# A change to a kernel

A Trainium2 kernel in Tile for eight cores. Each change is traced through the code before it is run; then its result is given, and at the end why.

## The inputs

From the reference program:

~~~python
kernel_name = 'mk_xattn_ffn_d1_seqx_r4_90013c'
~~~

The reference program's inputs, by name, type and shape, before any split over the cores:

~~~text
x: bfloat16 [4, 512, 512]
fside_BxS2xS2_0: bfloat16 [4, 512, 512]
ctx_1024: bfloat16 [4, 512, 256]
L0_ffn_gate_w: bfloat16 [8, 512]
L0_ffn_w1: bfloat16 [8, 512, 2048]
L0_ffn_b1: bfloat16 [8, 2048]
L0_ffn_w2: bfloat16 [8, 2048, 512]
L0_ffn_b2: bfloat16 [8, 512]
~~~

## The kernel

This version passes the check below. Lines that stand in the diff are not repeated here, as marked.

~~~python
import concourse.bass as bass
import concourse.tile as tile
from concourse import mybir
# ... lines 4 to 20 stand in the diff
        "fside_BxS2xS2_0": (("core_a", "core_b"), None, None),
        "ctx_1024": (("core_a", "core_b"), None, None),
    }
def kernel(tc, ins, outs):
    nc = tc.nc
    x, guw, dw_in = ins["x"], ins["fside_BxS2xS2_0"], ins["ctx_1024"]
    gate_w, w1, b1, w2, b2 = (ins["L0_ffn_" + n] for n in ("gate_w", "w1", "b1", "w2", "b2"))
# ... lines 28 to 284 stand in the diff
                    PE.matmul(xsp[:, c:c + 1], xn2[:, t, c * 128:(c + 1) * 128], ones[:, 0:1], start=(t == 0), stop=(t == 1))
            xs = T([128, 4], F32, "xs")
            V.tensor_copy(xs[:], xsp[:])
            lp = P([1, 8], F32, "lp")
            for c in range(4):
                PE.matmul(lp[:], xs[:, c:c + 1], gTf[:, c, :], start=(c == 0), stop=(c == 3))
# ... lines 291 to 339 stand in the diff
            for k in range(2):
                V.tensor_tensor(df[:, :, k], ls[:, :, k], mx[:], ALU.subtract)
            ex = T([128, 2, 2], F32, "ex")
            S.activation(ex[:], df[:], ACTF.Exp)
            sm = T([128, 2], F32, "sm")
            V.tensor_tensor(sm[:], ex[:, :, 0], ex[:, :, 1], ALU.add)
            V.reciprocal(sm[:], sm[:])
            rw = T([128, 2, 2], F32, "rw")
            for k in range(2):
# ... lines 349 to 365 stand in the diff
                    p0 = logical_to_physical_core_id(base, arm.node_id_4)
# ... lines 367 to 379 stand in the diff
~~~

## The check

Each version is built for the chip and then run in the instruction-level simulator with its race detector on. The run must end, and the outputs must be finite and agree with the reference within bounds. A version can fail by a data race, a semaphore race, a deadlock, NaN or inf, wrong values, a read of memory that it has not written, or a refusal by the build. The simulator fills memory that was never written with NaN and refuses most reads of bytes that still belong to an earlier tile. Tile gives a tile its slot at its first write; tiles of one tag take their slots in the order in which the code first writes them, while other ready work may be reordered; a deadlock over slots is found when the kernel is built. The race detector takes semaphore waits and drains, with what follows from them, as order. Queue order serves between TensorE's matmuls and transposes, except in the row-tile case below; on another engine it does not order a compute instruction's write after an earlier compute instruction's read, whatever the distance. It also counts as data races, when nothing orders them, two engines on one PSUM bank and 32-partition quadrant, reads included; two matmuls from different row tiles of one tiling mode into one bank and quadrant; and two Pool instructions in which different Q7 cores both read or both write the same 16 partitions, the cores being counted from each operand's start partition. A wait on an engine's compute instruction covers its earlier compute instructions. Most reads of SBUF or PSUM bytes last written under another tensor's name are refused, padding included.

## Change 1, to the kernel above

~~~diff
--- before.py
+++ after.py
@@ -4,17 +4,19 @@
 from concourse.libnrt import CoreAddress, get_dma_mask_from_physical
 from concourse.libnrt_rust import logical_to_physical_core_id
 BF = mybir.dt.bfloat16
+F16 = mybir.dt.float16
 F32 = mybir.dt.float32
 U32 = mybir.dt.uint32
 U16 = mybir.dt.uint16
 ALU = mybir.AluOpType
 ACTF = mybir.ActivationFunctionType
 AX = mybir.AxisListType
-MAGIC = 12582912.0
+RND = 1536.0
 EPS = 1e-6
 LN_EPS = 1e-5
 QMAX = 127.0
 GROUPS = [list(range(8))]
+PRE = 512
 def input_shard_spec():
     return {
         "x": (("core_a", "core_b"), None, None),
@@ -28,257 +30,340 @@
     out = outs[0]
     out_rows = out[:, :, :].rearrange("b s d -> (b s) d")
     V, S, G, PE = nc.vector, nc.scalar, nc.gpsimd, nc.tensor
-    with tc.sbuf_pool(name="sb", bufs=1) as sb, tc.psum_pool(name="ps", bufs=8) as pp:
+    with tc.sbuf_pool(name="sb", bufs=1) as sb, tc.psum_pool(name="ps", bufs=6) as pp, \
+            tc.psum_pool(name="pq", bufs=1) as pq:
         def T(shape, dt, name):
             return sb.tile(shape, dt, name=name)
         def P(shape, dt, name):
             return pp.tile(shape, dt, name=name, tag="ps")
         ident = T([128, 128], BF, "ident")
-        identf = T([128, 128], F32, "identf")
+        identh = T([128, 128], F16, "identh")
         ones = T([128, 128], BF, "ones")
         xt = T([128, 4, 512], BF, "xt")
         w = T([128, 4, 512], BF, "w")
         dw = T([128, 4, 256], BF, "dw")
         gw = T([8, 512], BF, "gw")
         b1r = T([128, 128], BF, "b1r")
-        pid = nc.sync.partition_id()
-        half = pid % 2
-        nc.sync.dma_start(
-            out=xt[:, 0:2, :], in_=x[0, bass.ds(half * 256, 256), :].rearrange("(t p) d -> p t d", p=128))
-        nc.sync.dma_start(
-            out=xt[:, 2:4, :], in_=x[0, bass.ds(256 - half * 256, 256), :].rearrange("(t p) d -> p t d", p=128))
-        nc.scalar.dma_start(out=w[:], in_=guw[0].rearrange("(t p) d -> p t d", p=128))
-        nc.scalar.dma_start(out=dw[:], in_=dw_in[0].rearrange("(t p) d -> p t d", p=128))
-        nc.sync.dma_start(out=gw[:], in_=gate_w[:, :])
-        nc.sync.dma_start(out=b1r[:], in_=b1[:, :].rearrange("e (t p) -> (e t) p", p=128))
-        G.memset(identf[:], 0.0)
-        G.affine_select(out=identf[:], in_=identf[:], compare_op=ALU.not_equal, fill=1.0, base=0,
-                        pattern=[[-1, 128]], channel_multiplier=1)
-        V.tensor_copy(ident[:], identf[:])
-        V.memset(ones[:], 1.0)
+        w1p = T([128, 8, 4, PRE], BF, "w1p")
         gat = [T([128, 8, 512], BF, f"gat{t}") for t in range(2)]
-        for t in range(2):
-            G.memset(gat[t][:], 0.0)
-        amall = T([16, 128], F32, "amall")
+        amall = T([128, 8, 2], F32, "amall")
         lgall = T([1, 8, 8], F32, "lgall")
-        bpair = nc.vector.partition_id() // 2
-        with tc.collective(replica_groups=GROUPS, sems=4, shared_outs=[amall[:], lgall[:], gat[0][:], gat[1][:]]) as cc:
-            def absmax_w(src, nt, width, name):
-                ab = T([128, nt, width], BF, name + "_ab")
-                V.tensor_scalar(ab[:].bitcast(U16), src[:].bitcast(U16), 0x7FFF, None, ALU.bitwise_and)
-                m2 = T([128, 2, width], BF, name + "_m2")
-                V.tensor_tensor(m2[:], ab[:, 0:2, :], ab[:, 2:4, :], ALU.max)
-                m1 = T([128, width], BF, name + "_m1")
-                V.tensor_tensor(m1[:], m2[:, 0, :], m2[:, 1, :], ALU.max)
-                nch = width // 128
-                ps = P([128, nch, 128], BF, name + "_ps")
-                for c in range(nch):
-                    PE.transpose(ps[:, c, :], m1[:, c * 128:(c + 1) * 128], ident[:])
-                am = T([128, nch], F32, name + "_am")
-                V.tensor_reduce(am[:], ps[:], AX.X, ALU.max)
-                return am
-            def transposed(src, nt, width, name):
-                nch = width // 128
-                dst = T([128, nch, nt * 128], BF, name)
-                for c in range(nch):
-                    ps = P([128, nt * 128], BF, name + f"_ps{c}")
-                    for t in range(nt):
-                        PE.transpose(ps[:, t * 128:(t + 1) * 128], src[:, t, c * 128:(c + 1) * 128], ident[:])
-                    S.copy(dst[:, c, :], ps[:])
-                return dst
-            def layernorm(src, nt, name, dst):
-                st = T([128, nt, 6], F32, name + "_st")
-                mv = T([128, nt, 2], F32, name + "_mv")
-                for t in range(nt):
-                    V.bn_stats(st[:, t, :], src[:, t, :])
-                    V.bn_aggr(mv[:, t, :], st[:, t, :])
-                sd = T([128, nt], F32, name + "_sd")
-                S.activation(sd[:], mv[:, :, 1], ACTF.Sqrt, bias=epsb[:])
-                rs = T([128, nt], F32, name + "_rs")
-                V.reciprocal(rs[:], sd[:])
-                for t in range(nt):
-                    V.tensor_scalar(dst[:, t, :], src[:, t, :], mv[:, t, 0:1], rs[:, t:t + 1], ALU.subtract, ALU.mult)
-            epsb = T([128, 1], F32, "epsb")
+        epsb = T([128, 1], F32, "epsb")
+        dum = T([128, 1], F32, "dum")
+        def dummy(func):
+            S.activation(dum[:], epsb[:], func)
+        with tc.collective(replica_groups=GROUPS, sems=5, shared_outs=[amall[:], lgall[:], gat[0][:], gat[1][:]]) as cc, \
+                tc.manual_schedule():
+            xr = x[0].rearrange("(t p) d -> p t d", p=128)
+            wr = guw[0].rearrange("(t p) d -> p t d", p=128)
+            for t in range(2):
+                nc.sync.dma_start(out=xt[:, t, :], in_=xr[:, t, :])
+                nc.scalar.dma_start(out=xt[:, t + 2, :], in_=xr[:, t + 2, :])
+            nc.sync.dma_start(out=w[:, 0:2, :], in_=wr[:, 0:2, :])
+            nc.scalar.dma_start(out=w[:, 2:4, :], in_=wr[:, 2:4, :])
+            nc.sync.dma_start(out=dw[:], in_=dw_in[0].rearrange("(t p) d -> p t d", p=128))
+            nc.sync.dma_start(out=gw[:], in_=gate_w[:, :])
+            nc.sync.dma_start(out=b1r[:], in_=b1[:, :].rearrange("e (t p) -> (e t) p", p=128))
+            for e in range(8):
+                nc.sync.dma_start(out=w1p[:, e, :, :], in_=w1[e, :, 0:PRE].rearrange("(c p) f -> p c f", p=128))
             V.memset(epsb[:], LN_EPS)
-            magb = T([128, 1], F32, "magb")
-            V.memset(magb[:], MAGIC)
+            dummy(ACTF.Sqrt)
+            G.memset(ident[:], 0.0)
+            G.affine_select(out=ident[:], in_=ident[:], compare_op=ALU.not_equal, fill=1.0, base=0,
+                            pattern=[[-1, 128]], channel_multiplier=1)
+            G.tensor_copy(identh[:], ident[:])
+            V.memset(ones[:], 1.0)
+            for t in range(2):
+                G.memset(gat[t][:, 0:1, :], 0.0)
+            ahalf = nc.scalar.partition_id() % 2
+            vpid = nc.vector.partition_id()
+            vhalf, bpair = vpid % 2, vpid // 2
             xn = T([128, 4, 512], BF, "xn")
-            layernorm(xt, 4, "ln1", xn)
-            ax = absmax_w(xn, 4, 512, "xam")
-            aw = absmax_w(w, 4, 512, "wam")
-            adw = absmax_w(dw, 4, 256, "dwam")
-            wT = transposed(w, 4, 512, "wT")
-            xnT = transposed(xn, 2, 512, "xnT")
-            dwT = transposed(dw, 4, 256, "dwT")
-            def recip_floor(a, n, name):
-                r = T([128, n], F32, name)
-                V.tensor_scalar(r[:], a[:], EPS, None, ALU.max)
-                V.reciprocal(r[:], r[:])
-                return r
-            raw = recip_floor(aw, 4, "raw")
-            radw = recip_floor(adw, 2, "radw")
+            st = T([128, 4, 6], F32, "st")
+            mv = T([128, 4, 2], F32, "mv")
+            sd = T([128, 4], F32, "sd")
+            rs = T([128, 4], F32, "rs")
+            nb = T([128, 2], F32, "nb")
+            ptx = pq.tile([128, 4, 4, 128], BF, name="ptx", tag="pq")
+            xnT = T([128, 2, 4, 128], BF, "xnT")
+            amx = T([128, 2, 4], F32, "amx")
+            def xtrans(t):
+                for c in range(4):
+                    PE.transpose(ptx[:, t, c, :], xn[:, t, c * 128:(c + 1) * 128], ident[:])
+            for t in (0, 2):
+                V.bn_stats(st[:, t, :], xt[:, t, :])
+            for t in (0, 2):
+                V.bn_aggr(mv[:, t, :], st[:, t, :])
+            S.activation(sd[:, 0:4:2], mv[:, 0:4:2, 1], ACTF.Sqrt, bias=epsb[:])
+            V.bn_stats(st[:, 1, :], xt[:, 1, :])
+            V.reciprocal(rs[:, 0:4:2], sd[:, 0:4:2])
+            V.bn_stats(st[:, 3, :], xt[:, 3, :])
+            V.scalar_tensor_tensor(nb[:], mv[:, 0:4:2, 0], -1.0, rs[:, 0:4:2], ALU.mult, ALU.mult)
+            for t in (1, 3):
+                V.bn_aggr(mv[:, t, :], st[:, t, :])
+            S.activation(xn[:, 0, :], xt[:, 0, :], ACTF.Identity, bias=nb[:, 0:1], scale=rs[:, 0:1])
+            S.activation(sd[:, 1:4:2], mv[:, 1:4:2, 1], ACTF.Sqrt, bias=epsb[:])
+            S.activation(xn[:, 2, :], xt[:, 2, :], ACTF.Identity, bias=nb[:, 1:2], scale=rs[:, 2:3])
+            wT = T([128, 4, 512], BF, "wT")
+            def wtrans(src, dst, c, nm):
+                ps = P([128, 512], BF, nm)
+                for t in range(4):
+                    PE.transpose(ps[:, t * 128:(t + 1) * 128], src[:, t, c * 128:(c + 1) * 128], ident[:])
+                S.copy(dst[:, c, :], ps[:])
+            wab = T([128, 4, 512], BF, "wab")
+            V.tensor_scalar(wab[:, 0:2, :].bitcast(U16), w[:, 0:2, :].bitcast(U16), 0x7FFF, None, ALU.bitwise_and)
+            V.reciprocal(rs[:, 1:4:2], sd[:, 1:4:2])
+            V.tensor_scalar(wab[:, 2:4, :].bitcast(U16), w[:, 2:4, :].bitcast(U16), 0x7FFF, None, ALU.bitwise_and)
+            for t in (1, 3):
+                V.tensor_scalar(xn[:, t, :], xt[:, t, :], mv[:, t, 0:1], rs[:, t:t + 1], ALU.subtract, ALU.mult)
+            xtrans(0)
+            wtrans(w, wT, 0, "wt0")
+            xtrans(1)
+            xtrans(2)
+            xtrans(3)
+            wtrans(w, wT, 1, "wt1")
+            V.tensor_tensor(wab[:, 0:2, :], wab[:, 0:2, :], wab[:, 2:4, :], ALU.max)
+            V.tensor_reduce(amx[:, 0, :], ptx[:, 0:2, :, :].rearrange("p t c k -> p c t k"), AX.XY, ALU.max,
+                            apply_absolute_value=True)
+            V.tensor_tensor(wab[:, 0, :], wab[:, 0, :], wab[:, 1, :], ALU.max)
+            pw = P([128, 4, 128], BF, "pw")
+            for c in range(4):
+                PE.transpose(pw[:, c, :], wab[:, 0, c * 128:(c + 1) * 128], ident[:])
+            wtrans(w, wT, 2, "wt2")
+            wtrans(w, wT, 3, "wt3")
+            aw = T([128, 4], F32, "aw")
+            raw = T([128, 4], F32, "raw")
+            V.tensor_reduce(amx[:, 1, :], ptx[:, 2:4, :, :].rearrange("p t c k -> p c t k"), AX.XY, ALU.max,
+                            apply_absolute_value=True)
+            V.tensor_reduce(aw[:], pw[:], AX.X, ALU.max)
+            ax = T([128, 4], F32, "ax")
+            V.tensor_tensor(ax[:], amx[:, 0, :], amx[:, 1, :], ALU.max)
+            V.tensor_scalar(raw[:], aw[:], EPS, None, ALU.max)
+            V.reciprocal(raw[:], raw[:])
+            S.copy(xnT[:], ptx[:, bass.ds(ahalf * 2, 2), :, :])
             def smooth(a, rw_, n, name):
                 q = T([128, n], F32, name + "_q")
                 V.scalar_tensor_tensor(q[:], a[:], EPS, rw_[:], ALU.max, ALU.mult)
-                r = T([128, n], F32, name + "_r")
-                S.activation(r[:], q[:], ACTF.Sqrt)
-                sbf = T([128, n], BF, name + "_bf")
-                V.tensor_scalar(sbf[:], r[:], EPS, None, ALU.max)
-                sf = T([128, n], F32, name + "_f")
-                V.tensor_copy(sf[:], sbf[:])
-                si = T([128, n], F32, name + "_i")
-                V.reciprocal(si[:], sf[:])
-                return sf, si
-            def diag(v, n, name):
+                V.tensor_scalar(q[:], q[:], EPS * EPS, None, ALU.max)
+                s_ = T([128, n], BF, name + "_s")
+                S.activation(s_[:], q[:], ACTF.Sqrt)
+                si = T([128, n], BF, name + "_i")
+                with nc.allow_low_precision("bf16 smoothing factors"):
+                    V.reciprocal(si[:], s_[:])
+                return s_, si
+            def diags(v, n, name):
                 d = T([128, n, 128], BF, name)
-                for c in range(n):
-                    V.tensor_scalar(d[:, c, :], ident[:], v[:, c:c + 1], None, ALU.mult)
+                V.tensor_tensor(d[:], ident[:].rearrange("p (o k) -> p o k", o=1).to_broadcast([128, n, 128]),
+                                v[:].rearrange("p (n o) -> p n o", o=1).to_broadcast([128, n, 128]), ALU.mult)
                 return d
-            def scales(rm, n, name):
-                sc = T([128, n], F32, name + "_sc")
-                V.tensor_scalar(sc[:], rm[:], EPS, 1.0 / QMAX, ALU.max, ALU.mult)
-                m = T([128, n], F32, name + "_m")
-                V.reciprocal(m[:], sc[:])
-                return sc, m
-            def rounded(m, n, name):
-                mb = T([128, n], BF, name + "_b")
-                V.tensor_copy(mb[:], m[:])
-                mf = T([128, n], F32, name + "_bf")
-                V.tensor_copy(mf[:], mb[:])
-                return mf
-            def lowpart(m, mf, n, name):
-                lo = T([128, n], F32, name)
-                V.tensor_tensor(lo[:], m[:], mf[:], ALU.subtract)
-                return lo
-            def bcast(v, n, name):
-                d = diag(v, n, name + "_d")
-                ps = P([128, n, 128], F32, name + "_ps")
-                for c in range(n):
-                    PE.matmul(ps[:, c, :], ones[:], d[:, c, :], start=True, stop=True)
-                o = T([128, n, 128], F32, name)
-                S.copy(o[:], ps[:])
-                return o[:].rearrange("p n k -> p (n k)")
             s1, s1i = smooth(ax, raw, 4, "s1")
-            ds1 = diag(s1, 4, "ds1")
-            ds1i = diag(s1i, 4, "ds1i")
-            def wquant(wsrc, wTs, dsx, sx, nch, width, name):
-                rm = T([128, 4], F32, name + "_rm")
-                per = 512 // width
-                for t0 in range(0, 4, per):
-                    ps = P([128, per, width], F32, name + f"_ws{t0}")
-                    for k in range(per):
-                        t = t0 + k
-                        for c in range(nch):
-                            PE.matmul(ps[:, k, c * 128:(c + 1) * 128], wTs[:, c, t * 128:(t + 1) * 128], dsx[:, c, :],
-                                      start=True, stop=True)
-                    V.tensor_reduce(rm[:, t0:t0 + per], ps[:], AX.X, ALU.max, apply_absolute_value=True)
-                _, m = scales(rm, 4, name)
-                mf = rounded(m, 4, name + "_m")
-                sc = T([128, 4], F32, name + "_sce")
-                V.reciprocal(sc[:], mf[:])
-                dm = diag(mf, 4, name + "_dm")
-                q = T([128, nch, 512], BF, name + "_q")
+            ds1 = diags(s1, 4, "ds1")
+            ds1i = diags(s1i, 4, "ds1i")
+            dwT = T([128, 2, 512], BF, "dwT")
+            for c in range(2):
+                wtrans(dw, dwT, c, f"dwt{c}")
+            dummy(ACTF.Silu)
+            wxn = {}
+            def scaled(name, lhs, dsx, nch):
+                ps = P([128, nch * 128], F32, name)
                 for c in range(nch):
-                    ps = P([128, 512], F32, name + f"_qp{c}")
-                    for t in range(4):
-                        PE.matmul(ps[:, t * 128:(t + 1) * 128], wsrc[:, t, c * 128:(c + 1) * 128], dm[:, t, :],
-                                  start=True, stop=True)
-                    y = T([128, 512], F32, name + f"_y{c}")
-                    S.activation(y[:], ps[:], ACTF.Identity, bias=magb[:], scale=sx[:, c:c + 1])
-                    V.tensor_scalar(q[:, c, :], y[:], MAGIC, None, ALU.subtract)
-                return q, sc
-            def xquant(src, srcT, dsi, si, nch, width, name):
-                rm = T([128, 2], F32, name + "_rm")
-                per = 512 // width
-                for t0 in range(0, 2, per):
-                    ps = P([128, per, width], F32, name + f"_xs{t0}")
-                    for k in range(per):
-                        t = t0 + k
-                        for c in range(nch):
-                            PE.matmul(ps[:, k, c * 128:(c + 1) * 128], srcT[:, c, t * 128:(t + 1) * 128], dsi[:, c, :],
-                                      start=True, stop=True)
-                    V.tensor_reduce(rm[:, t0:t0 + per], ps[:], AX.X, ALU.max, apply_absolute_value=True)
-                sc, m = scales(rm, 2, name)
-                mf = rounded(m, 2, name + "_m")
-                lo = lowpart(m, mf, 2, name + "_lo")
-                dh = diag(mf, 2, name + "_dh")
-                dl = diag(lo, 2, name + "_dl")
-                q = T([128, nch, 256], BF, name + "_q")
-                for c0 in range(0, nch, 2):
-                    ps = P([128, 2, 256], F32, name + f"_qp{c0}")
-                    y = T([128, 2, 256], F32, name + f"_y{c0}")
-                    for k in range(2):
-                        c = c0 + k
-                        for t in range(2):
-                            o = ps[:, k, t * 128:(t + 1) * 128]
-                            PE.matmul(o, src[:, t, c * 128:(c + 1) * 128], dh[:, t, :], start=True, stop=False)
-                            PE.matmul(o, src[:, t, c * 128:(c + 1) * 128], dl[:, t, :], start=False, stop=True)
-                        S.activation(y[:, k, :], ps[:, k, :], ACTF.Identity, bias=magb[:], scale=si[:, c:c + 1])
-                    V.tensor_scalar(q[:, c0:c0 + 2, :], y[:], MAGIC, None, ALU.subtract)
-                return q, sc
-            wq, wsc = wquant(w, wT, ds1, s1, 4, 512, "wq")
-            xq, xsc = xquant(xn, xnT, ds1i, s1i, 4, 512, "xq")
-            xsb = bcast(xsc, 2, "xsb")
-            aT = T([128, 2, 256], BF, "aT")
-            sil = T([128, 2, 256], F32, "sil")
-            gg = T([128, 2, 256], F32, "gg")
-            uu = T([128, 2, 256], F32, "uu")
-            for j in range(2):
+                    PE.matmul(ps[:, c * 128:(c + 1) * 128], lhs(c), dsx[:, c, :], start=True, stop=True)
+                wxn[name] = ps
+            rm = T([128, 6], F32, "rm")
+            sc = T([128, 6], BF, "sc")
+            scf = T([128, 6], F32, "scf")
+            mm = T([128, 6], F32, "mm")
+            qn = T([128, 6, 512], F16, "qn")
+            xq = T([128, 4, 256], BF, "xq")
+            wq = T([128, 4, 512], BF, "wq")
+            order = [("w", 0, 2), ("w", 2, 3), ("x", 0, 0), ("x", 1, 1), ("w", 1, 4), ("w", 3, 5)]
+            def lhs_of(kind, t):
+                if kind == "x":
+                    return lambda c: xnT[:, t, c, :]
+                return lambda c: wT[:, c, t * 128:(t + 1) * 128]
+            for kind, t, i in order:
+                scaled(f"ws{i}", lhs_of(kind, t), ds1 if kind == "w" else ds1i, 4)
+            def red(i):
+                V.tensor_reduce(rm[:, i:i + 1], wxn[f"ws{i}"][:], AX.X, ALU.max, apply_absolute_value=True)
+            def mkscale(i):
+                V.tensor_scalar(sc[:, i:i + 2], rm[:, i:i + 2], EPS, 1.0 / QMAX, ALU.max, ALU.mult)
+            def mkm(i):
+                V.reciprocal(mm[:, i:i + 2], sc[:, i:i + 2])
+                V.tensor_copy(scf[:, i:i + 2], sc[:, i:i + 2])
+            def quant(i):
+                S.activation(qn[:, i, :], wxn[f"ws{i}"][:], ACTF.Copy, bias=RND, scale=mm[:, i:i + 1])
+            tp = {}
+            def qtrans(i):
+                ps = P([128, 4, 128], F16, f"qt{i}")
+                for c in range(4):
+                    PE.transpose(ps[:, c, :], qn[:, i, c * 128:(c + 1) * 128], identh[:])
+                tp[i] = ps
+            def qevac(i, dst, t):
+                V.tensor_scalar(dst[:, :, t * 128:(t + 1) * 128], tp[i][:], RND, None, ALU.subtract)
+            red(2); red(3); mkscale(2)
+            red(0); mkm(2)
+            quant(2); quant(3)
+            red(1); mkscale(0)
+            qtrans(2)
+            red(4); mkm(0)
+            quant(0); quant(1)
+            qtrans(3)
+            qevac(2, wq, 0)
+            red(5); mkscale(4)
+            qevac(3, wq, 2)
+            mkm(4)
+            quant(4); quant(5)
+            qtrans(0); qtrans(1)
+            qevac(0, xq, 0); qevac(1, xq, 1)
+            xsd = T([128, 2, 128], BF, "xsd")
+            V.tensor_tensor(xsd[:], ident[:].rearrange("p (o k) -> p o k", o=1).to_broadcast([128, 2, 128]),
+                            sc[:, 0:2].rearrange("p (n o) -> p n o", o=1).to_broadcast([128, 2, 128]), ALU.mult)
+            xsp_ = P([128, 256], F32, "xsp_")
+            PE.matmul(xsp_[:], ones[:], xsd[:].rearrange("p n k -> p (n k)"), start=True, stop=True)
+            xsb = T([128, 256], BF, "xsb")
+            S.copy(xsb[:], xsp_[:])
+            hps = {}
+            def gateup(j):
                 hp = P([128, 2, 256], F32, f"hp{j}")
                 for k in range(2):
                     o = j + 2 * k
                     for c in range(4):
                         PE.matmul(hp[:, k, :], wq[:, c, o * 128:(o + 1) * 128], xq[:, c, :], start=(c == 0), stop=(c == 3))
-                V.tensor_tensor(gg[:, j, :], hp[:, 0, :], xsb, ALU.mult)
-                S.activation(sil[:, j, :], gg[:, j, :], ACTF.Silu, scale=wsc[:, j:j + 1])
-                V.tensor_tensor(uu[:, j, :], hp[:, 1, :], xsb, ALU.mult)
-                V.scalar_tensor_tensor(aT[:, j, :], uu[:, j, :], wsc[:, j + 2:j + 3], sil[:, j, :], ALU.mult, ALU.mult)
+                hps[j] = hp
+            gateup(0)
+            qtrans(4); qtrans(5)
+            qevac(4, wq, 1); qevac(5, wq, 3)
+            gateup(1)
+            aT = T([128, 2, 256], BF, "aT")
+            sil = T([128, 2, 256], BF, "sil")
+            gg = T([128, 2, 256], F32, "gg")
+            uu = T([128, 2, 256], BF, "uu")
             amo = T([128, 2], F32, "amo")
-            V.tensor_reduce(amo[:], aT[:], AX.X, ALU.max, apply_absolute_value=True)
-            amp = P([2, 128], F32, "amp")
-            PE.transpose(amp[:], amo[:], identf[:])
-            amr = T([2, 128], F32, "amr")
-            V.tensor_copy(amr[:], amp[:])
-            inc = cc.remote_dma_broadcast_einops(amall[:], amr[:], remote_sem=cc.sems[0], repeat="R p f -> S (R p) f")
-            cc.wait_inc(cc.sems[0], inc, acquire=[amall[:]])
-            an = T([128, 2, 256], BF, "an")
-            ap_ = P([128, 2, 256], BF, "anp")
-            for t in range(2):
-                for j in range(2):
-                    PE.transpose(ap_[:, t, j * 128:(j + 1) * 128], aT[:, j, t * 128:(t + 1) * 128], ident[:])
-            S.copy(an[:], ap_[:])
-            amt = P([128, 16], F32, "amt")
-            PE.transpose(amt[:], amall[:], identf[0:16, 0:16])
-            ams = T([128, 16], F32, "ams")
-            V.tensor_copy(ams[:], amt[:])
-            aa = T([128, 2], F32, "aa")
-            V.tensor_tensor(aa[:], ams[:, bass.ds(bpair * 4, 2)], ams[:, bass.ds(bpair * 4 + 2, 2)], ALU.max)
-            s2, s2i = smooth(aa, radw, 2, "s2")
-            ds2 = diag(s2, 2, "ds2")
-            ds2i = diag(s2i, 2, "ds2i")
-            dq, dsc = wquant(dw, dwT, ds2, s2, 2, 256, "dq")
-            aq, asc = xquant(an, aT, ds2i, s2i, 2, 256, "aq")
-            dsb = bcast(dsc, 4, "dsb")
-            x1 = T([128, 2, 512], F32, "x1")
-            for t in range(2):
-                yp = P([128, 512], F32, f"yp{t}")
-                for j in range(2):
-                    PE.matmul(yp[:], aq[:, j, t * 128:(t + 1) * 128], dq[:, j, :], start=(j == 0), stop=(j == 1))
-                V.scalar_tensor_tensor(x1[:, t, :], yp[:], asc[:, t:t + 1], dsb, ALU.mult, ALU.mult)
-                V.tensor_tensor(x1[:, t, :], x1[:, t, :], xt[:, t, :], ALU.add)
-            xn2 = T([128, 2, 512], BF, "xn2")
-            layernorm(x1, 2, "ln2", xn2)
+            for j in range(2):
+                V.tensor_tensor(gg[:, j, :], hps[j][:, 0, :], xsb[:], ALU.mult)
+                S.activation(sil[:, j, :], gg[:, j, :], ACTF.Silu, scale=scf[:, 2 + 2 * j:3 + 2 * j])
+                V.scalar_tensor_tensor(uu[:, j, :], hps[j][:, 1, :], scf[:, 3 + 2 * j:4 + 2 * j], xsb[:], ALU.mult, ALU.mult)
+            for j in range(2):
+                V.tensor_tensor(aT[:, j, :], sil[:, j, :], uu[:, j, :], ALU.mult)
+                V.tensor_reduce(amo[:, j:j + 1], aT[:, j, :], AX.X, ALU.max, apply_absolute_value=True)
+            dummy(ACTF.Sqrt)
+            inc = cc.remote_dma_broadcast_einops(amall[:], amo[:], remote_sem=cc.sems[0], repeat="R p f -> S p R f")
+            dab = T([128, 4, 256], BF, "dab")
+            V.tensor_scalar(dab[:].bitcast(U16), dw[:].bitcast(U16), 0x7FFF, None, ALU.bitwise_and)
+            V.tensor_tensor(dab[:, 0:2, :], dab[:, 0:2, :], dab[:, 2:4, :], ALU.max)
+            V.tensor_tensor(dab[:, 0, :], dab[:, 0, :], dab[:, 1, :], ALU.max)
+            pd = P([128, 2, 128], BF, "pd")
+            for c in range(2):
+                PE.transpose(pd[:, c, :], dab[:, 0, c * 128:(c + 1) * 128], ident[:])
+            adw = T([128, 2], F32, "adw")
+            radw = T([128, 2], F32, "radw")
+            V.tensor_reduce(adw[:], pd[:], AX.X, ALU.max)
+            V.tensor_scalar(radw[:], adw[:], EPS, None, ALU.max)
+            V.reciprocal(radw[:], radw[:])
             gp = P([128, 4, 8], BF, "gp")
             for c in range(4):
                 PE.transpose(gp[:, c, :], gw[:, c * 128:(c + 1) * 128], ident[0:8, 0:8])
             gT = T([128, 4, 8], BF, "gT")
-            V.tensor_copy(gT[:], gp[:])
             gTf = T([128, 4, 8], F32, "gTf")
-            V.tensor_copy(gTf[:], gT[:])
+            S.copy(gT[:], gp[:])
+            S.copy(gTf[:], gp[:])
             b1p = P([128, 128], BF, "b1p")
             PE.transpose(b1p[:], b1r[:], ident[:])
             b1T = T([128, 8, 16], F32, "b1T")
-            V.tensor_copy(b1T[:].rearrange("p e t -> p (e t)"), b1p[:])
+            S.copy(b1T[:].rearrange("p e t -> p (e t)"), b1p[:])
+            cc.wait_inc(cc.sems[0], inc, acquire=[amall[:]])
+            aa = T([128, 2], F32, "aa")
+            V.tensor_tensor(aa[:], amall[:, bass.ds(bpair * 2, 1), :].rearrange("p r f -> p (r f)"),
+                            amall[:, bass.ds(bpair * 2 + 1, 1), :].rearrange("p r f -> p (r f)"), ALU.max)
+            s2, s2i = smooth(aa, radw, 2, "s2")
+            ds2 = diags(s2, 2, "ds2")
+            ds2i = diags(s2i, 2, "ds2i")
+            rm2 = T([128, 6], F32, "rm2")
+            sc2 = T([128, 6], BF, "sc2")
+            scf2 = T([128, 6], F32, "scf2")
+            mm2 = T([128, 6], F32, "mm2")
+            qn2 = T([128, 6, 256], F16, "qn2")
+            aq = T([128, 2, 256], BF, "aq")
+            dq = T([128, 2, 512], BF, "dq")
+            p2 = {}
+            def scaled2(i0, lhs, dsx):
+                ps = P([128, 2, 256], F32, f"w2s_{i0}")
+                for k in range(2):
+                    for c in range(2):
+                        PE.matmul(ps[:, k, c * 128:(c + 1) * 128], lhs(k, c), dsx[:, c, :], start=True, stop=True)
+                p2[i0] = ps
+            def red2(i0):
+                V.tensor_reduce(rm2[:, i0:i0 + 2], p2[i0][:], AX.X, ALU.max, apply_absolute_value=True)
+            def mkscale2(i0):
+                V.tensor_scalar(sc2[:, i0:i0 + 2], rm2[:, i0:i0 + 2], EPS, 1.0 / QMAX, ALU.max, ALU.mult)
+            def mkm2(i0):
+                V.reciprocal(mm2[:, i0:i0 + 2], sc2[:, i0:i0 + 2])
+            def quant2(i0):
+                for k in range(2):
+                    S.activation(qn2[:, i0 + k, :], p2[i0][:, k, :], ACTF.Copy, bias=RND, scale=mm2[:, i0 + k:i0 + k + 1])
+            t2 = {}
+            def qtrans2(i0):
+                ps = P([128, 2, 2, 128], F16, f"q2t_{i0}")
+                for k in range(2):
+                    for c in range(2):
+                        PE.transpose(ps[:, c, k, :], qn2[:, i0 + k, c * 128:(c + 1) * 128], identh[:])
+                t2[i0] = ps
+            def qevac2(i0, dst, lo):
+                V.tensor_scalar(dst[:, :, lo:lo + 256], t2[i0][:].rearrange("p c k o -> p c (k o)"), RND, None, ALU.subtract)
+            scaled2(2, lambda k, c: dwT[:, c, k * 128:(k + 1) * 128], ds2)
+            scaled2(4, lambda k, c: dwT[:, c, (k + 2) * 128:(k + 3) * 128], ds2)
+            scaled2(0, lambda k, c: aT[:, c, k * 128:(k + 1) * 128], ds2i)
+            red2(2); red2(4); mkscale2(2); mkscale2(4)
+            mkm2(2); mkm2(4)
+            quant2(2)
+            red2(0); mkscale2(0)
+            dsd = T([128, 4, 128], BF, "dsd")
+            V.tensor_tensor(dsd[:], ident[:].rearrange("p (o k) -> p o k", o=1).to_broadcast([128, 4, 128]),
+                            sc2[:, 2:6].rearrange("p (n o) -> p n o", o=1).to_broadcast([128, 4, 128]), ALU.mult)
+            mkm2(0)
+            V.tensor_copy(scf2[:, 0:2], sc2[:, 0:2])
+            quant2(0)
+            quant2(4)
+            dsp = P([128, 512], F32, "dsp")
+            PE.matmul(dsp[:], ones[:], dsd[:].rearrange("p n k -> p (n k)"), start=True, stop=True)
+            dsb = T([128, 512], BF, "dsb")
+            qtrans2(2)
+            qevac2(2, dq, 0)
+            qtrans2(0)
+            qevac2(0, aq, 0)
+            qtrans2(4)
+            qevac2(4, dq, 256)
+            S.copy(dsb[:], dsp[:])
+            x1 = T([128, 2, 512], F32, "x1")
+            st2 = T([128, 2, 6], F32, "st2")
+            mv2 = T([128, 2, 2], F32, "mv2")
+            sd2 = T([128, 2], F32, "sd2")
+            rs2 = T([128, 2], F32, "rs2")
+            nb2 = T([128, 1], F32, "nb2")
+            xn2 = T([128, 2, 512], BF, "xn2")
+            yps = []
+            for t in range(2):
+                yp = P([128, 512], F32, f"yp{t}")
+                for j in range(2):
+                    PE.matmul(yp[:], aq[:, j, t * 128:(t + 1) * 128], dq[:, j, :], start=(j == 0), stop=(j == 1))
+                yps.append(yp)
+            y1s = T([128, 512], BF, "y1s")
+            S.activation(y1s[:], yps[1][:], ACTF.Copy, scale=scf2[:, 1:2])
+            V.scalar_tensor_tensor(x1[:, 0, :], yps[0][:], scf2[:, 0:1], dsb[:], ALU.mult, ALU.mult)
+            V.tensor_tensor(y1s[:], y1s[:], dsb[:], ALU.mult)
+            V.tensor_tensor(x1[:, 0, :], x1[:, 0, :],
+                            xt[:, bass.ds(vhalf * 2, 1), :].rearrange("p t d -> p (t d)"), ALU.add)
+            V.tensor_tensor(x1[:, 1, :], y1s[:],
+                            xt[:, bass.ds(vhalf * 2 + 1, 1), :].rearrange("p t d -> p (t d)"), ALU.add)
+            V.bn_stats(st2[:, 0, :], x1[:, 0, :])
+            V.bn_stats(st2[:, 1, :], x1[:, 1, :])
+            for t in range(2):
+                V.bn_aggr(mv2[:, t, :], st2[:, t, :])
+            S.activation(sd2[:], mv2[:, :, 1], ACTF.Sqrt, bias=epsb[:])
+            V.reciprocal(rs2[:], sd2[:])
+            for t in range(2):
+                V.tensor_scalar(xn2[:, t, :], x1[:, t, :], mv2[:, t, 0:1], rs2[:, t:t + 1], ALU.subtract, ALU.mult)
+            dummy(ACTF.Gelu_apprx_tanh)
             xsp = P([128, 4], F32, "xsp")
             for c in range(4):
                 for t in range(2):
@@ -291,49 +376,63 @@
             lr = T([1, 8], F32, "lr")
             V.tensor_copy(lr[:], lp[:])
             inc = cc.remote_dma_broadcast_einops(lgall[:], lr[:], remote_sem=cc.sems[1], repeat="R p f -> S p R f")
-            cc.wait_inc(cc.sems[1], inc, acquire=[lgall[:]])
-            xn2T = transposed(xn2, 2, 512, "xn2T")
+            xn2T = T([128, 4, 256], BF, "xn2T")
+            for c0 in range(0, 4, 2):
+                ps = P([128, 2, 256], BF, f"x2t{c0}")
+                for k in range(2):
+                    for t in range(2):
+                        PE.transpose(ps[:, k, t * 128:(t + 1) * 128], xn2[:, t, (c0 + k) * 128:(c0 + k + 1) * 128], ident[:])
+                V.tensor_copy(xn2T[:, c0:c0 + 2, :], ps[:])
             Lp = P([128, 2, 8], F32, "Lp")
             for t in range(2):
                 for c in range(4):
                     PE.matmul(Lp[:, t, :], xn2T[:, c, t * 128:(t + 1) * 128], gT[:, c, :], start=(c == 0), stop=(c == 3))
             L = T([128, 2, 8], F32, "L")
             V.tensor_copy(L[:], Lp[:])
+            cc.wait_inc(cc.sems[1], inc, acquire=[lgall[:]])
             lsum = T([1, 8], F32, "lsum")
             V.tensor_reduce(lsum[:], lgall[:].rearrange("p r e -> p e r"), AX.X, ALU.add)
             top = T([1, 8], F32, "top")
             V.max(top[:], lsum[:])
             idx = T([1, 8], U32, "idx")
             V.max_index(idx[:], top[:], lsum[:])
+            ep = [nc.tensor.value_load(idx[0:1, k:k + 1], min_val=0, max_val=7) for k in range(2)]
+            ev = [nc.vector.value_load(idx[0:1, k:k + 1], min_val=0, max_val=7) for k in range(2)]
             es = [nc.sync.value_load(idx[0:1, k:k + 1], min_val=0, max_val=7) for k in range(2)]
-            ev = [nc.vector.value_load(idx[0:1, k:k + 1], min_val=0, max_val=7) for k in range(2)]
-            w1s = [T([128, 4, 2048], BF, f"w1s{k}") for k in range(2)]
+            NR = 2048 - PRE
+            w1s = [T([128, 4, NR], BF, f"w1s{k}") for k in range(2)]
             w2s = [T([128, 16, 512], BF, f"w2s{k}") for k in range(2)]
             b2s = T([1, 2, 512], BF, "b2s")
             for k in range(2):
                 src = w1[bass.ds(es[k], 1), :, :].rearrange("e (c p) f -> p (e c) f", p=128)
-                for q in range(4):
-                    nc.sync.dma_start(out=w1s[k][:, :, q * 512:(q + 1) * 512], in_=src[:, :, q * 512:(q + 1) * 512])
-            for k in range(2):
+                for lo in range(0, NR, 512):
+                    nc.sync.dma_start(out=w1s[k][:, :, lo:lo + 512], in_=src[:, :, PRE + lo:PRE + lo + 512])
+            for k in range(2):
+                nc.sync.dma_start(out=b2s[:, k, :], in_=b2[bass.ds(es[k], 1), :])
                 src = w2[bass.ds(es[k], 1), :, :].rearrange("e (t p) d -> p (e t) d", p=128)
                 for q in range(4):
                     nc.sync.dma_start(out=w2s[k][:, q * 4:(q + 1) * 4, :], in_=src[:, q * 4:(q + 1) * 4, :])
-                nc.sync.dma_start(out=b2s[:, k, :], in_=b2[bass.ds(es[k], 1), :])
             b1s = T([128, 2, 16], F32, "b1s")
             ls = T([128, 2, 2], F32, "ls")
             for k in range(2):
                 V.tensor_copy(b1s[:, k, :], b1T[:, bass.ds(ev[k], 1), :].rearrange("p e t -> p (e t)"))
                 V.tensor_copy(ls[:, :, k:k + 1], L[:, :, bass.ds(ev[k], 1)])
             hT = [T([128, 16, 256], BF, f"hT{k}") for k in range(2)]
-            for k in range(2):
-                for f0 in range(0, 16, 2):
-                    ps = P([128, 2, 256], F32, f"fh{k}_{f0}")
-                    for q in range(2):
-                        f = f0 + q
-                        for c in range(4):
-                            PE.matmul(ps[:, q, :], w1s[k][:, c, f * 128:(f + 1) * 128], xn2T[:, c, :],
-                                      start=(c == 0), stop=(c == 3))
-                        S.activation(hT[k][:, f, :], ps[:, q, :], ACTF.Gelu_apprx_tanh, bias=b1s[:, k, f:f + 1])
+            def hid(k, f):
+                ps = P([128, 256], F32, f"fh{k}_{f}")
+                for c in range(4):
+                    if f < PRE // 128:
+                        lhs = w1p[:, bass.ds(ep[k], 1), c, f * 128:(f + 1) * 128].rearrange("p e f -> p (e f)")
+                    else:
+                        lhs = w1s[k][:, c, f * 128 - PRE:f * 128 - PRE + 128]
+                    PE.matmul(ps[:], lhs, xn2T[:, c, :], start=(c == 0), stop=(c == 3))
+                S.activation(hT[k][:, f, :], ps[:], ACTF.Gelu_apprx_tanh, bias=b1s[:, k, f:f + 1])
+            for k in range(2):
+                for f in range(PRE // 128):
+                    hid(k, f)
+            for k in range(2):
+                for f in range(PRE // 128, 16):
+                    hid(k, f)
             mx = T([128, 2], F32, "mx")
             V.tensor_tensor(mx[:], ls[:, :, 0], ls[:, :, 1], ALU.max)
             df = T([128, 2, 2], F32, "df")
@@ -349,17 +448,8 @@
                 V.tensor_tensor(rw[:, :, k], ex[:, :, k], sm[:], ALU.mult)
             fin = [T([128, 512], BF, f"fin{t}") for t in range(2)]
             acc = [T([128, 512], F32, f"acc{t}") for t in range(2)]
-            for t in range(2):
-                for k in range(2):
-                    ps = P([128, 512], F32, f"fy{t}{k}")
-                    PE.matmul(ps[:], ones[0:1, :], b2s[:, k, :], start=True, stop=False)
-                    for f in range(16):
-                        PE.matmul(ps[:], hT[k][:, f, t * 128:(t + 1) * 128], w2s[k][:, f, :], start=False, stop=(f == 15))
-                    if k == 0:
-                        V.scalar_tensor_tensor(acc[t][:], ps[:], rw[:, t, 0:1], x1[:, t, :], ALU.mult, ALU.add)
-                    else:
-                        V.scalar_tensor_tensor(fin[t][:], ps[:], rw[:, t, 1:2], acc[t][:], ALU.mult, ALU.add)
-            for t in range(2):
+            ov = out_rows.rearrange("(r t p) d -> t p r d", t=2, p=128)
+            def send(i, t, lo, hi):
                 for arm in tc.SwitchCoreId([mybir.EngineType.Pool], n=128):
                     r = arm.logical % 8
                     base = arm.logical - r
@@ -367,13 +457,26 @@
                     if r == 0:
                         total = 0
                         for q in range(1, 8):
-                            pq = logical_to_physical_core_id(base + q, arm.node_id_4)
-                            total += get_dma_mask_from_physical(pq, p0).bit_count()
-                        cc.wait_inc(cc.sems[2 + t], total, acquire=[gat[t][:]])
+                            pq_ = logical_to_physical_core_id(base + q, arm.node_id_4)
+                            total += get_dma_mask_from_physical(pq_, p0).bit_count()
+                        cc.wait_inc(cc.sems[2 + i], total, acquire=[gat[t][:, :, lo:hi]])
                     else:
                         dst = CoreAddress.from_physical(p0)
-                        cc.remote_dma(gat[t][:, r, :], fin[t][:], remote_sem=cc.sems[2 + t], pid=dst.pnc,
+                        cc.remote_dma(gat[t][:, r, lo:hi], fin[t][:, lo:hi], remote_sem=cc.sems[2 + i], pid=dst.pnc,
                                       routing_id=dst.rid, dma_engine_mask=get_dma_mask_from_physical(arm.pa.phys, p0))
-                ov = out_rows.rearrange("(r t p) d -> t p r d", t=2, p=128)
-                nc.sync.dma_start(out=ov[t][:, 0:1, :], in_=fin[t][:].rearrange("p (o d) -> p o d", o=1))
-                nc.sync.dma_start(out=ov[t][:, 1:8, :], in_=gat[t][:, 1:8, :])
+            def store(t, lo, hi):
+                nc.sync.dma_start(out=ov[t][:, 0:1, lo:hi], in_=fin[t][:, lo:hi].rearrange("p (o d) -> p o d", o=1))
+                nc.sync.dma_start(out=ov[t][:, 1:8, lo:hi], in_=gat[t][:, 1:8, lo:hi])
+            pieces = [(0, 0, 512), (1, 0, 256), (1, 256, 512)]
+            for i, (t, lo, hi) in enumerate(pieces):
+                for k in range(2):
+                    ps = P([128, hi - lo], F32, f"fy{i}{k}")
+                    PE.matmul(ps[:], ones[0:1, :], b2s[:, k, lo:hi], start=True, stop=False)
+                    for f in range(16):
+                        PE.matmul(ps[:], hT[k][:, f, t * 128:(t + 1) * 128], w2s[k][:, f, lo:hi], start=False, stop=(f == 15))
+                    if k == 0:
+                        V.scalar_tensor_tensor(acc[t][:, lo:hi], ps[:], rw[:, t, 0:1], x1[:, t, lo:hi], ALU.mult, ALU.add)
+                    else:
+                        V.scalar_tensor_tensor(fin[t][:, lo:hi], ps[:], rw[:, t, 1:2], acc[t][:, lo:hi], ALU.mult, ALU.add)
+                send(i, t, lo, hi)
+                store(t, lo, hi)
~~~

### Trace

1. The diff, in order.
   - Constants: `MAGIC` becomes `RND = 1536.0`; fp16 and `PRE = 512` arrive.
   - Pools: tag "ps" goes from 8 to 6 slots, and pool `pq` holds one tile, `ptx`.
   - Setup: `identh`, `w1p` and `amall` [128,8,2] are new. The `gat` memset shrinks to row 0. `sems` becomes 5, and `tc.manual_schedule()` is added.
   - Layernorm and quantization are rewritten. x is loaded in fixed order, with core-parity slices `ahalf` and `vhalf`.
   - Maxima, the gate/up and down products and layernorm 2 are re-laid.
   - `xn2T`, the expert loads and `hid` change; `value_load` on TensorE is new.
   - The tail becomes three pieces on semaphores 2, 3 and 4.

2. PSUM space. `ptx` is 4·4·128·2 = 4096 bytes, two banks. Six "ps" tiles take one bank each: `hp` is 2·256·4 = 2048, `ws` 512·4 = 2048 and `w2s_` 2048. 6 + 2 = 8 banks, exactly the memory. Rows t=0,1 of `ptx` fill one bank and t=2,3 the other, so no transpose crosses a bank.

3. Do six slots deadlock?
   - The six `ws` tiles are written in the order i = 2,3,0,1,4,5 and fill all slots. The first newcomer, `qt2`, comes after `quant(2); quant(3)`, the last readers of `ws2` and `ws3`. `qt3` takes the other.
   - `qt0` and `qt1` follow `quant(0); quant(1)`. `xsp_` and `hp0` follow `quant(4); quant(5)`. `qt4` and `qt5` come after `qevac(2…)` and `qevac(3…)`. `hp1` comes after the evacuation of `qt0`.
   - Second layer: `dsp` is written before `q2t_2`. Live then are w2s_2, w2s_4, w2s_0 and dsp, with two slots left for `q2t_2` and `q2t_0`. `q2t_4` reuses a `w2s_` slot whose `quant2` has been issued.
   - `yp0` and `yp1` come after those. Each later `fh` tile is read by one activation.

   Every release precedes its need in written order.

4. SBUF in bytes. `w1p` 32768, `gat` 16384, `w1s` 24576, `w2s` 32768, `hT` 16384: 122880. The middle tiles:
   - xt, w, xn, wT, wab, wq, x1, acc at 4096: 32768.
   - qn 6144, qn2 3072: 9216.
   - dw, xnT, dwT, xq, gg, dab, dq, xn2, xn2T, b2s, fin at 2048: 22528.
   - gw, four 1024-byte tiles among ds1, ds1i, aT, sil, then uu, aq, dsd, dsb, y1s: 10240.
   - 256- and 512-byte tiles: 3840, and small ones under 4000 even when padded.

   The total is under 205700, against the about 208 KiB usable that the Trainium skill's SBUF page gives. It fits with at least about 7 KiB over.

5. Are the bank neighbours safe? `V.tensor_reduce(amx[:, 0, :], ptx[:, 0:2…` reads bank one while PE may write bank two. `S.copy(xnT[:], ptx[:, bass.ds(ahalf * 2, 2), :, :])` may touch either bank, after both Vector reductions. It is one tensor, so Tile orders each same-bank pair of engines. `dst` slices in `qevac` are disjoint tile ranges. No unordered pair appears.

6. Is fp16 rounding right? Values 1536 ± 128 lie in 1024..2048, where fp16 steps by 1, so `ACTF.Copy, bias=RND` rounds to an integer. The transpose keeps fp16 output in PSUM, and the PSUM page says that a transpose writes the input dtype. `RND` is then subtracted exactly. With `sc` rounded to bf16, the largest code is about 127.5, which bf16 holds as an integer.

7. Do the indices match? i=2,3 are weight rows 0 and 2 (gate 0, up 0), and i=4,5 are rows 1 and 3. `scf[:, 2 + 2 * j]` and `scf[:, 3 + 2 * j]` pick gate j and up j. `gateup(0)` uses o=0,2, evacuated by `qevac(2, wq, 0)` and `qevac(3, wq, 2)`; `gateup(1)` uses 1,3. `mkscale(4)` reads `rm[:, 4:6]` after `red(4)` and `red(5)`. `scf2` is copied only for 0:2, and only these are read. `amall` at ranks 2·bpair and 2·bpair+1 is the batch pair.

8. Do other operands hold? `uu` takes one PSUM input, as does `gg`; Pool touches only SBUF. `si` is written in bf16 under `allow_low_precision`, and reductions write fp32. `hid` for f=0..3 reads `w1p` at `ep[k]`; f=4 reads `w1s` offset 0 and f=15 offset 1408..1535, inside 1536. Those columns are loaded from `PRE + lo`, lo = 0, 512, 1024. `nb2` is never read.

9. Are accumulation groups safe? In `hp` the k=1 start clears the bank's bits after group k=0 has ended; data stays. In `fy`, the bias matmul starts and 16 follow. No two groups are open in one bank.

10. Semaphores: `cc.sems[2 + i]` with i=0..2 reaches index 4, inside `sems=5`. Each piece has its own semaphore, so increments of piece 1 cannot meet the wait of piece 2. `acquire` names the same columns that `store` reads.

11. The shrunken memset. Who writes `gat[t][:, 1:8, lo:hi]` before `store` reads it? On core 0 the seven peers do, each row r, and `cc.wait_inc(cc.sems[2 + i], total…` covers them. Row 0 is not stored from `gat`, and remote writes never hit row 0, so the memset cannot race them. On cores 1 to 7 rows 1..7 are never written, and `store` copies whatever is there to that core's `out`. Previously those were zeros, not the other cores' results, so the passing version gave a wrong full output there; a check of values on these cores would have failed it. Only core 0's `out` can be what is compared. Whether such a plain DMA copy is refused for its NaN content is not shown in the printed lines. The tile itself owns its bytes, so no earlier tile is read. This stays the open risk.

12. Precision: `si`, `uu`, `sil`, `y1s` and `dsb` become bf16. Errors of about 2^-9 enter the scaled values; some int8 codes flip. The expert choice sums logits over all tokens and cores, which damps them. The bound is not printed.

13. Weighing: slots, space, banks, indices and semaphores close. The riskiest access is the `store` of `gat` rows 1..7; on core 0 it is closed by `cc.wait_inc(cc.sems[2 + i], total, acquire=[gat[t][:, :, lo:hi]])`. On the other cores it copies unwritten bytes into an output that was already not the result. The forecast is a pass, with that copy (NaN or an unwritten read) as the main doubt.

Verdict before the run: it passes the check (chance of passing: 64 in 100).

### Result

The version read memory that it had not written, or went out of bounds.

~~~text
concourse.bass_interp.WorkerFailure: Worker process crashed during simulation: 2 (exit code 1), 3 (exit code 1), 4 (exit code 1), 5 (exit code 1), 6 (exit code 1), 7 (exit code 1), 8 (exit code 1)
Worker 2 raised RuntimeError: Attempt to read data for sbuf tensor gat0_112 (id: 15) accessed memory that's uninitialized
(The other workers' errors are in this exception's `raised`, and on stderr.)
~~~

## Trying a fix

Step 11 found it. The message's `gat0_112` is likely `gat[0]`: workers 2 to 8 are cores 1 to 7, whose rows 1..7 lost their zeros when the memset shrank to `0:1`. `gat[1]` has the same gap. Zeroing must precede remote writes, hence before `tc.collective`.

~~~diff
--- before.py
+++ after.py
@@ -49,4 +49,6 @@
         amall = T([128, 8, 2], F32, "amall")
         lgall = T([1, 8, 8], F32, "lgall")
+        for t in range(2):
+            G.memset(gat[t][:], 0.0)
         epsb = T([128, 1], F32, "epsb")
         dum = T([128, 1], F32, "dum")
@@ -74,6 +76,4 @@
             G.tensor_copy(identh[:], ident[:])
             V.memset(ones[:], 1.0)
-            for t in range(2):
-                G.memset(gat[t][:, 0:1, :], 0.0)
             ahalf = nc.scalar.partition_id() % 2
             vpid = nc.vector.partition_id()
~~~

Every row of both `gat` tiles is now written on every core before `store` reads it. The memsets stand before `tc.collective`, where the passing version had them, so peers' writes on core 0 should be ordered as there. No tile, slot or semaphore is added. The doubts are a race between the memset and those writes, and wrong values from the bf16 factors that the early stop hid. Chance of passing: 85 in 100.

The patched version passed the check.

The run confirms that clearing all rows ahead of the collective ends the unwritten read, with finite outputs within bounds and no race reported; it was not run on a chip. The patch cures the fault. It gives up the narrowing of the clear to row 0 and the clear's place behind the identity setup on Pool. The try's "hence before `tc.collective`" is not proven: a full clear inside the collective was not run.

## Why change 1 failed

The rule is the check's own: a read of memory that the version has not written is a failure. Before the change `G.memset(gat[t][:], 0.0)` protected the copy of `gat` rows 1..7 to `out`. That copy, which `store` now makes, stands outside the switch and so runs on every core.

On a chip the read would return leftover bytes, and only into outputs that held zeros in the passing kernel, so likely only the checker objects.

The trace in hindsight. Step 11 asked the right question and found the answer, then left it as "the open risk" because a refusal "is not shown in the printed lines". The check's text states it outright, and it adds that never-written memory is NaN. The remark "no earlier tile is read" answered only the other half of that rule. Which core's output is compared had no bearing, since the read itself fails.

Step 13 therefore turned a certain failure into a doubt. The patched version passed with the bf16 factors of step 12 as they were, so precision was not a second fault.

Step 4's entries for `acc` and `fin` hold on a recount: each `acc` tile is 2048 bytes per partition and each `fin` tile 1024, so each pair is one entry of its group.

To carry over. When a change narrows a memset, list for every core the bytes each later read covers, including reads outside a core switch; bytes that only one core receives remotely stay unwritten on the others.
